# A change to a kernel

A Trainium2 kernel in Tile for eight cores. Each change is traced through the code before it is run; then its result is given, and at the end why.

## The inputs

From the reference program:

~~~python
kernel_name = 'mk_seq_postln_d2_jaxref_r8_37ae21'
~~~

The reference program's inputs, by name, type and shape, before any split over the cores:

~~~text
L0_attn_x: bfloat16 [4, 1024, 128]
L0_attn_t: bfloat16 [512, 128]
L0_ffn_w_shared_in: bfloat16 [128, 256]
L0_ffn_w_shared_out: bfloat16 [128, 128]
L0_ffn_w1_shared: bfloat16 [128, 256]
L0_ffn_w2: bfloat16 [8, 128, 128]
L0_ffn_w_gate: bfloat16 [128, 8]
L0_ffn_gate_bias: bfloat16 [8]
L1_attn_phazor: bfloat16 [128, 2]
L1_attn_phazor_init: bfloat16 [128, 2]
L1_attn_last_conv_re: bfloat16 [128]
L1_attn_last_conv_im: bfloat16 [128]
L1_ffn_w_shared_in: bfloat16 [128, 256]
L1_ffn_w_shared_out: bfloat16 [128, 128]
L1_ffn_w1_shared: bfloat16 [128, 256]
L1_ffn_w2: bfloat16 [8, 128, 128]
L1_ffn_w_gate: bfloat16 [128, 8]
L1_ffn_gate_bias: bfloat16 [8]
~~~

## The kernel

This version passes the check below.

~~~python
import concourse.bass as bass
from concourse import mybir
bf16 = mybir.dt.bfloat16
f16 = mybir.dt.float16
f32 = mybir.dt.float32
Alu = mybir.AluOpType
Act = mybir.ActivationFunctionType
X_AX = mybir.AxisListType.X
SH = ("core_a", "core_b", "hbm")
EPS = 1e-5
def input_shard_spec():
    return {"L0_attn_x": (None, None, SH), "L0_attn_t": (None, SH)}
def kernel(tc, ins, outs):
    from contextlib import ExitStack
    with ExitStack() as st:
        _body(tc, ins, outs, st)
def _body(tc, ins, outs, st):
    nc = tc.nc
    out = outs[0]
    V, A, Gp, PE = nc.vector, nc.scalar, nc.gpsimd, nc.tensor
    cst = st.enter_context(tc.sbuf_pool(name="cst", bufs=1))
    wk = st.enter_context(tc.sbuf_pool(name="wk", bufs=2))
    dr = st.enter_context(tc.tile_pool(name="dr", bufs=1, space=bass.MemoryType.DRAM))
    ps = st.enter_context(tc.psum_pool(name="ps", bufs=1))
    def bank(name, tag, bufs, dt=f32):
        return ps.tile([128, 512], dt, name=name, tag=tag, bufs=bufs)
    def big(name):
        return bank(name, "big", 3)
    def acc_bank(name):
        return bank(name, "acc", 4)
    def tr_bank(name, dt=f32):
        return bank(name, "tr", 1, dt)
    def warm(dst, n):
        for _ in range(n):
            PE.matmul(dst, ident[:], wsrc, start=True, stop=True)
    st.enter_context(
        tc.manual_schedule(
            engines={mybir.EngineType.PE, mybir.EngineType.Activation, mybir.EngineType.DVE, mybir.EngineType.Pool}
        )
    )
    x_in, t_in = ins["L0_attn_x"], ins["L0_attn_t"]
    X = cst.tile([128, 4, 8, 16], bf16, name="X")
    TT = cst.tile([128, 640, 16], bf16, name="TT")
    tpad = dr.tile([256, 16], bf16, name="tpad")
    zt = cst.tile([128, 16], bf16, name="zt")
    praw = cst.tile([128, 6], bf16, name="praw")
    V.memset(zt[:], 0.0)
    def skew_ap(base, row0, nrows):
        a = base[row0 : row0 + 1, :]
        return bass.AP(a.tensor, a.offset, [[16, 64], [1, nrows * 16]])
    def flat(t):
        return t.rearrange("p u c -> p (u c)")
    W = []
    for L in ("L0_ffn", "L1_ffn"):
        d = {}
        d["win"] = cst.tile([128, 256], bf16, name=L + "win")
        d["w1"] = cst.tile([128, 256], bf16, name=L + "w1")
        d["wout"] = cst.tile([128, 128], bf16, name=L + "wout")
        d["w2"] = cst.tile([128, 8, 128], bf16, name=L + "w2")
        d["wg"] = cst.tile([128, 8], bf16, name=L + "wg")
        d["gb"] = cst.tile([1, 8], bf16, name=L + "gb")
        W.append(d)
    def load_small(q, L, d):
        q.dma_start(out=d["wg"][:], in_=ins[L + "_w_gate"][:, :])
        q.dma_start(out=d["w1"][:], in_=ins[L + "_w1_shared"][:, :])
        q.dma_start(out=d["win"][:], in_=ins[L + "_w_shared_in"][:, :])
        q.dma_start(out=d["gb"][:], in_=ins[L + "_gate_bias"][:].unsqueeze(0))
        q.dma_start(out=d["wout"][:], in_=ins[L + "_w_shared_out"][:, :])
    def load_w2(q, L, d):
        q.dma_start(out=d["w2"][:], in_=ins[L + "_w2"][:, :, :].rearrange("e h c -> h e c"))
    nc.sync.dma_start(out=X[:].rearrange("p b i c -> p (b i) c"), in_=x_in[:, :, :].rearrange("b (i j) c -> j (b i) c", j=128))
    nc.scalar.dma_start(out=tpad[192:256, :], in_=t_in[0:64, :])
    nc.sync.dma_start(out=flat(TT[0:64, 128:320, :]), in_=skew_ap(t_in, 1, 192))
    nc.scalar.dma_start(out=tpad[64:192, :], in_=zt[:])
    nc.sync.dma_start(out=flat(TT[0:64, 320:448, :]), in_=skew_ap(t_in, 193, 128))
    nc.scalar.dma_start(out=praw[:, 0:2], in_=ins["L1_attn_phazor"][:, :])
    nc.sync.dma_start(out=flat(TT[0:64, 448:576, :]), in_=skew_ap(t_in, 321, 128))
    nc.scalar.dma_start(out=tpad[0:64, :], in_=t_in[448:512, :])
    nc.sync.dma_start(out=flat(TT[0:64, 64:128, :]), in_=skew_ap(tpad, 129, 64))
    nc.sync.dma_start(out=flat(TT[0:64, 576:640, :]), in_=skew_ap(tpad, 1, 64))
    load_w2(nc.sync, "L0_ffn", W[0])
    load_small(nc.sync, "L0_ffn", W[0])
    nc.sync.dma_start(out=praw[:, 2:4], in_=ins["L1_attn_phazor_init"][:, :])
    nc.sync.dma_start(out=praw[:, 4:5], in_=ins["L1_attn_last_conv_re"][:].unsqueeze(1))
    nc.sync.dma_start(out=praw[:, 5:6], in_=ins["L1_attn_last_conv_im"][:].unsqueeze(1))
    flip = cst.tile([128, 128], bf16, name="flip")
    identb = cst.tile([128, 128], bf16, name="identb")
    ident = cst.tile([128, 128], f16, name="ident")
    wsrc = X[:].rearrange("p b i c -> p (b i c)")[:, 0:224]
    nhalf = cst.tile([128, 2], f32, name="nhalf")
    half = cst.tile([128, 1], f32, name="half")
    ones = cst.tile([1, 128], bf16, name="ones")
    iota = cst.tile([128, 512], f32, name="iota")
    scr = cst.tile([128, 1], f32, name="scr")
    for t, base, step in ((flip, -127, 1), (identb, 0, -1)):
        Gp.memset(t[:], 0.0)
        Gp.affine_select(
            out=t[:], in_=t[:], compare_op=Alu.not_equal, fill=1.0, base=base, pattern=[[step, 128]], channel_multiplier=1
        )
    Gp.memset(nhalf[:], -0.5)
    Gp.memset(half[:], 0.5)
    Gp.memset(ones[:], 1.0)
    A.activation(out=scr[:], in_=zt[:, 0:1], func=Act.Exp)
    a2s = cst.tile([128, 8, 64], f16, name="a2s")
    a2d = cst.tile([128, 8, 4, 16], f16, name="a2d")
    Kall = cst.tile([128, 8, 2], f32, name="Kall")
    Ks = cst.tile([128, 2], f32, name="Ks")
    x4 = cst.tile([128, 4, 128], bf16, name="x4")
    fin = cst.tile([128, 8, 4, 128], bf16, name="fin")
    cc = st.enter_context(tc.collective(replica_groups=[list(range(8))], shared_outs=[a2d[:], Kall[:], fin[:]], sems=6))
    s_a2a, s_k, *s_f = cc.sems
    Gp.tensor_copy(ident[:], identb[:])
    Gp.iota(iota[:], pattern=[[1, 512]], base=0, channel_multiplier=0, allow_small_or_imprecise_dtypes=True)
    sel = cst.tile([128, 8, 9], f32, name="sel")
    Gp.memset(sel[:], 0.0)
    for q in range(8):
        c = q - 1 if q % 2 else 8
        Gp.memset(sel[:, q, c : c + 1], 1.0)
    pf = cst.tile([128, 6], f32, name="pf")
    sm = cst.tile([128, 48], f32, name="sm")
    UB = cst.tile([128, 3, 17], f32, name="UB")
    UA = cst.tile([128, 3, 33], f32, name="UA")
    rt = cst.tile([128, 512], f32, name="rt")
    tmp = cst.tile([128, 2, 16], f32, name="tmp")
    msel = cst.tile([128, 9], f32, name="msel")
    def col(i, n=1):
        return sm[:, i : i + n]
    def stt(o, a, s, b, op0=Alu.mult, op1=Alu.add):
        return V.scalar_tensor_tensor(out=o, in0=a, scalar=s, in1=b, op0=op0, op1=op1)
    def ts(o, a, s, op=Alu.mult):
        return V.tensor_scalar(out=o, in0=a, scalar1=s, scalar2=None, op0=op)
    def table_head():
        V.tensor_copy(pf[:, 0:2], praw[:, 0:2])
        V.memset(UB[:, 0:3, 0:1], 0.0)
        V.tensor_mul(col(8, 2), pf[:, 0:2], pf[:, 0:2])
        V.memset(UA[:, 0:3, 0:1], 0.0)
        V.tensor_add(col(0), col(8), col(9))
        V.memset(UB[:, 1, 0:1], 1.0)
        V.memset(UA[:, 1, 0:1], 1.0)
        Gp.tensor_tensor(out=col(1), in0=col(0), in1=half[:], op=Alu.pow)
    def table_base1():
        ts(col(3), col(1), -1.0)
        V.reciprocal(col(2), col(1))
        A.activation(out=col(6), in_=col(1), func=Act.Exp, scale=-1.0)
        A.activation(out=rt[:], in_=iota[:], func=Act.Exp, scale=col(3))
        A.activation(out=scr[:], in_=zt[:, 0:1], func=Act.Silu)
    def table_base2():
        ts(UB[:, 1:3, 1], pf[:, 0:2], col(2))
    def power_step(P, k):
        ts(tmp[:, :, 0:k], P[:, 1:3, 1 : k + 1], P[:, 1, k : k + 1])
        h = (k + 1) // 2
        ts(P[:, 0, k - h + 1 : k + 1], P[:, 2, k - h + 1 : k + 1], -1.0)
        stt(P[:, 1:3, k + 1 : 2 * k + 1], P[:, 0:2, 1 : k + 1], P[:, 2, k : k + 1], tmp[:, :, 0:k])
    XF = cst.tile([128, 4, 8, 16], bf16, name="XF")
    pxf = tr_bank("pxf")
    PE.matmul(pxf[:], flip[:], X[:].rearrange("p b i c -> p b (i c)"), start=True, stop=True)
    pc = acc_bank("pc")
    PE.matmul(
        pc[:].rearrange("p (c f) -> p f c", c=16),
        identb[:],
        X[:].rearrange("p b i c -> p (b i) c"),
        start=True,
        stop=False,
        skip_group_check=True,
    )
    def conv_copy(d):
        hi = 128 * d + 128 if d < 4 else 576
        V.tensor_copy(flat(TT[64:128, 128 * d : hi, :]), flat(TT[0:64, 128 * d + 64 : hi + 64, :]))
    def conv_mm(d, last=False):
        for c in range(16):
            PE.matmul(
                pc[:].rearrange("p (c b i) -> p c b i", c=16, b=4)[:, c, :, d:8],
                TT[:, 128 * d : 128 + 128 * d, c],
                XF[:, :, 0 : 8 - d, c],
                start=False,
                stop=(last and c == 15),
                skip_group_check=True,
            )
    V.memset(TT[0:64, 0:64, :], 0.0)
    V.memset(TT[64:128, 576:640, :], 0.0)
    pid = nc.vector.partition_id()
    V.tensor_copy(msel[:], sel[:, bass.ds(pid, 1), :].rearrange("p a b -> p (a b)"))
    xfv = XF[:].rearrange("p b i c -> p (b i c)")
    V.tensor_copy(xfv, pxf[:])
    conv_copy(1)
    conv_mm(1)
    conv_copy(2)
    conv_mm(2)
    table_head()
    conv_copy(3)
    conv_mm(3)
    table_base1()
    table_base2()
    conv_copy(0)
    conv_mm(0)
    power_step(UB, 1)
    conv_copy(4)
    conv_mm(4, True)
    power_step(UB, 2)
    power_step(UB, 4)
    power_step(UB, 8)
    V.tensor_copy(UA[:, 1:3, 1], UB[:, 1:3, 16])
    ts(UB[:, 0, 9:17], UB[:, 2, 9:17], -1.0)
    pcv = pc[:].rearrange("p (c f) -> p f c", c=16)
    a2v = a2s[:].rearrange("p h (i c) -> p (h i) c", c=16)
    A.copy(a2v, pcv)
    inc = cc.remote_dma_broadcast_einops(
        a2d[:].rearrange("p q i c -> p q (i c)"), a2s[:], remote_sem=s_a2a, rearrange="R p S f -> S p R f"
    )
    cc.wait_inc(s_a2a, inc, acquire=[a2d[:]])
    for nm in ("w2", "wg", "w1", "win", "gb", "wout"):
        t = W[1][nm]
        Gp.memset(t[:, 0, 0:1] if nm == "w2" else t[:, 0:1], 0.0)
    load_w2(nc.sync, "L1_ffn", W[1])
    load_small(nc.sync, "L1_ffn", W[1])
    for k in (1, 2, 4):
        power_step(UA, k)
    CS = cst.tile([128, 2, 512], f16, name="CS")
    PQ = cst.tile([128, 2, 512], f16, name="PQ")
    E = cst.tile([128, 2, 512], f16, name="E")
    M = cst.tile([128, 2, 2, 256], f32, name="M")
    def table_half(h):
        def v(t):
            return t.rearrange("p k (a b) -> p k a b", b=16)
        tk = slice(256 * h, 256 * h + 256)
        ar, ai = (UA[:, k, 16 * h : 16 * h + 16].unsqueeze(2).to_broadcast([128, 16, 16]) for k in (1, 2))
        for k in range(2):
            br, bi = (UB[:, k + q, 0:16].unsqueeze(1).to_broadcast([128, 16, 16]) for q in (1, 0))
            Gp.tensor_mul(v(M[:, 0])[:, k], ar, br)
            Gp.tensor_mul(v(M[:, 1])[:, k], ai, bi)
            Gp.tensor_add(CS[:, k, tk], M[:, 0, k, :], M[:, 1, k, :])
    def table_e(k):
        Gp.tensor_mul(E[:, k, :], CS[:, k, :], rt[:])
    phr, phim = pf[:, 2:3], pf[:, 3:4]
    Dg = cst.tile([128, 3, 128], f16, name="Dg")
    def table_k():
        Gp.tensor_copy(KM[:, 0, 0:2], Ak)
        Gp.tensor_scalar(out=KM[:, 1, 0:1], in0=Ak[:, 1:2], scalar1=-1.0, scalar2=None, op0=Alu.mult)
        Gp.tensor_copy(KM[:, 1, 1:2], Ak[:, 0:1])
        Gp.tensor_copy(KT[:, 0, 2:3], Bk[:, 0:1])
        Gp.tensor_scalar(out=KT[:, 1, 2:3], in0=Bk[:, 1:2], scalar1=-1.0, scalar2=None, op0=Alu.mult)
        Gp.tensor_scalar(out=ll[:, 1:2], in0=ll[:, 1:2], scalar1=-1.0, scalar2=None, op0=Alu.mult)
        Gp.tensor_tensor(out=KP[:, :, 8], in0=ll, in1=msel[:, 8:9].to_broadcast([128, 2]), op=Alu.mult)
    def table_pq():
        for k, (x, y) in enumerate(((0, 2), (1, 0))):
            q = big("pq")
            PE.matmul(q[:], Dg[:, 0, :], CS[:, k, :], start=True, stop=False)
            PE.matmul(q[:], Dg[:, 1 if k else 2, :], CS[:, 1 - k, :], start=False, stop=True)
            A.copy(PQ[:, k, :], q[:])
    lam, ll, l512, t512, Ak, Bk = col(12, 3), col(16, 2), col(20, 3), col(24, 3), col(28, 2), col(30, 2)
    KM = cst.tile([128, 2, 3], f32, name="KM")
    KT = cst.tile([128, 2, 3], f32, name="KT")
    KP = cst.tile([128, 2, 9], f32, name="KP")
    K = cst.tile([128, 2], f32, name="K")
    def cmul(o, p, wr, wi, t):
        return [lambda: ts(col(t, 2), p[:, 1:3], wr), lambda: stt(o, p[:, 0:2], wi, col(t, 2))]
    def ua_steps():
        q = []
        for k in (8, 16):
            a, b, c = (slice(1, k + 1), slice(k // 2 + 1, k + 1), slice(k + 1, 2 * k + 1))
            q += [
                lambda k=k, a=a: ts(tmp[:, :, 0:k], UA[:, 1:3, a], UA[:, 1, k : k + 1]),
                lambda b=b: ts(UA[:, 0, b], UA[:, 2, b], -1.0),
                lambda k=k, a=a, c=c: stt(UA[:, 1:3, c], UA[:, 0:2, a], UA[:, 2, k : k + 1], tmp[:, :, 0:k]),
            ]
        return q + [lambda: ts(UA[:, 0, 17:33], UA[:, 2, 17:33], -1.0)]
    fill = [
        *ua_steps(),
        lambda: V.tensor_copy(pf[:, 2:6], praw[:, 2:6]),
        lambda: ts(lam, UB[:, 0:3, 1], col(6)),
        lambda: ts(t512, UA[:, 0:3, 32], col(6)),
        lambda: ts(l512, t512, rt[:, 511:512]),
        *cmul(ll, lam, pf[:, 4:5], pf[:, 5:6], 34),
        *cmul(Ak, t512, phr, phim, 36),
        *cmul(Bk, l512, ll[:, 0:1], ll[:, 1:2], 38),
    ]
    def gap(n=1):
        for _ in range(n):
            if fill:
                fill.pop(0)()
    class Stats:
        def __init__(self, views):
            self.views, self.n = views, len(views)
            self.mv = wk.tile([128, 2, 2], f32, name="mv", tag="mv", bufs=6)
            self.rs = wk.tile([128, 2], f32, name="rs", tag="rs", bufs=6)
            self.ve = wk.tile([128, 2], f32, name="ve", tag="ve", bufs=6)
            self.bs = []
        def bn(self):
            for v in self.views:
                bs = wk.tile([128, 6], f32, name="bs", tag="bs", bufs=8)
                V.bn_stats(out=bs[:], in_=v)
                self.bs.append(bs)
        def ag(self):
            for i, bs in enumerate(self.bs):
                V.bn_aggr(out=self.mv[:, i, :], in_=bs[:])
        def fin(self):
            n = self.n
            ts(self.ve[:, 0:n], self.mv[:, 0:n, 1], EPS, Alu.add)
            Gp.tensor_tensor(out=self.rs[:, 0:n], in0=self.ve[:, 0:n], in1=nhalf[:, 0:n], op=Alu.pow)
        def __getitem__(self, i):
            if i >= self.n:
                raise IndexError
            return self.views[i], self.mv[:, i, 0:1], self.rs[:, i : i + 1]
    def ln_stats(views):
        a, b = Stats(views[0:2]), Stats(views[2:4])
        a.bn()
        gap()
        a.ag()
        gap()
        a.fin()
        b.bn()
        gap()
        b.ag()
        gap()
        b.fin()
        return a, b
    def ln_norm(s, o, on_act=False):
        v, m, r = s
        if on_act:
            nb = wk.tile([128, 1], f32, name="nb", tag="nb", bufs=5)
            stt(nb[:], m, -1.0, r, op1=Alu.mult)
            A.activation(out=o, in_=v, func=Act.Identity, scale=r, bias=nb[:])
        else:
            V.tensor_scalar(out=o, in0=v, scalar1=m, scalar2=r, op0=Alu.subtract, op1=Alu.mult)
    def tr_tile():
        b = tr_bank("tr")
        return b[:, 0:256].bitcast(f16), b[:, 288:512]
    def tr_half(xn, h, pt):
        for i in (2 * h, 2 * h + 1):
            PE.transpose(pt[:, 128 * i : 128 * i + 128], xn[:, i, :], ident[:])
    def transpose_half(xn, xT, h, pt):
        tk = slice(256 * h, 256 * h + 256)
        tr_half(xn, h, pt)
        A.copy(xT[:, tk], pt[:, tk])
    def tiles(t):
        return [t[:, i, :] for i in range(4)]
    class Ffn:
        def __init__(self, xn, xT, w):
            self.xn, self.xT, self.w = xn, xT, w
            self.hs, self.p = [], []
            self.m8, self.D, self.Mk, self.wd = (
                wk.tile([128, 4, 8], dt, name=nm, tag=nm) for nm, dt in (("m8", f32), ("D", f32), ("Mk", f32), ("wd", f16))
            )
            self.acc, self.zs, self.zw = [None] * 4, [None] * 4, [None] * 4
        def up_mm(self, p, h, c):
            tk = slice(256 * h, 256 * h + 256)
            for k, nm in enumerate(("w1", "win")):
                PE.matmul(p[:, 256 * k : 256 * k + 256], self.w[nm][:, c : c + 128], self.xT[:, tk], start=True, stop=True)
        def up_a(self, h):
            pl, pa = acc_bank("pl")[:, 0:16].rearrange("p (i e) -> p i e", e=8), big("pa")
            for i in range(2):
                PE.matmul(pl[:, i, :], ones[:], self.w["gb"][:], start=True, stop=False)
                PE.matmul(
                    pl[:, i, :],
                    self.xT[:, 256 * h + 128 * i : 256 * h + 128 * i + 128],
                    self.w["wg"][:],
                    start=False,
                    stop=True,
                )
            self.up_mm(pa, h, 0)
            sg = wk.tile([128, 512], f16, name="sg", tag="sg")
            A.activation(out=sg[:], in_=pa[:], func=Act.Silu)
            self.p.append([sg, pl])
        def up_b(self, h):
            pb = acc_bank("pb")
            self.up_mm(pb, h, 128)
            self.p[h].append(pb)
        def gate(self, h):
            hd = wk.tile([128, 2, 256], f16, name="hd", tag="hd")
            sg, _, pb = self.p[h]
            V.tensor_tensor(out=hd[:].rearrange("p k t -> p (k t)"), in0=pb[:], in1=sg[:], op=Alu.mult)
            self.hs.append(hd)
        def top(self, h):
            pl, t2, b2 = self.p[h][1], slice(2 * h, 2 * h + 2), [128, 2, 8]
            m8 = self.m8
            return [
                lambda: V.max(out=m8[:, 2 * h, :], in_=pl[:, 0, :]),
                lambda: V.max(out=m8[:, 2 * h + 1, :], in_=pl[:, 1, :]),
                lambda: V.tensor_tensor(
                    out=self.D[:, t2, :], in0=pl, in1=m8[:, t2, 0:1].to_broadcast(b2), op=Alu.subtract
                ),
                lambda: V.tensor_tensor(out=self.Mk[:, t2, :], in0=pl, in1=m8[:, t2, 1:2].to_broadcast(b2), op=Alu.is_ge),
            ]
        def route(self):
            def g(name, n=8):
                return wk.tile([128, 4, n], f32, name=name, tag=name)
            Th, dn, Ex, Wm, sx, rx = g("Th"), g("dn"), g("Ex"), g("Wm"), g("sx", 1), g("rx", 1)
            A.activation(out=Th[:], in_=self.D[:], func=Act.Tanh, scale=0.5)
            return [
                lambda: V.tensor_scalar(out=dn[:], in0=Th[:], scalar1=-1.0, scalar2=1.0, op0=Alu.mult, op1=Alu.add),
                lambda: V.reciprocal(dn[:], dn[:]),
                lambda: stt(Ex[:], Th[:], 1.0, dn[:], op0=Alu.add, op1=Alu.mult),
                lambda: V.tensor_reduce(out=sx[:, :, 0], in_=Ex[:], axis=X_AX, op=Alu.add),
                lambda: V.tensor_tensor(out=Wm[:], in0=Ex[:], in1=self.Mk[:], op=Alu.mult),
                lambda: V.reciprocal(rx[:], sx[:]),
                lambda: V.tensor_tensor(out=self.wd[:], in0=Wm[:], in1=rx[:].to_broadcast([128, 4, 8]), op=Alu.mult),
            ]
        def down(self, i, direct=()):
            h, j = divmod(i, 2)
            self.zs[i] = []
            for k in range(2):
                zs = wk.tile([128, 128, 4], bf16, name="zs", tag="zs", bufs=8)
                z = big("z")
                PE.matmul(
                    z[:], self.hs[h][:, 0, 128 * j : 128 * j + 128], self.w["w2"][:, 4 * k : 4 * k + 4, :], start=True, stop=True
                )
                zv = z[:].rearrange("p (e c) -> p e c", e=4)
                if k in direct:
                    self.zs[i].append(zv.rearrange("p e c -> p c e"))
                else:
                    A.copy(zs[:].rearrange("p c e -> p e c"), zv)
                    self.zs[i].append(zs[:])
            self.zw[i] = [None, None]
        def weigh(self, i, k, eng=V):
            zw = wk.tile([128, 128, 4], bf16, name="zw", tag="zw", bufs=8)
            wd = self.wd[:, i, 4 * k : 4 * k + 4]
            eng.tensor_tensor(
                out=zw[:], in0=self.zs[i][k], in1=wd.unsqueeze(1).to_broadcast([128, 128, 4]), op=Alu.mult
            )
            self.zw[i][k] = zw
        def summ(self, i):
            h, j = divmod(i, 2)
            a = acc_bank("acc")[:, 0:128]
            PE.matmul(a, self.hs[h][:, 1, 128 * j : 128 * j + 128], self.w["wout"][:], start=True, stop=False)
            PE.matmul(a, ident[:], self.xn[:, i, :], start=False, stop=False)
            for e in range(8):
                PE.matmul(a, ident[:], self.zw[i][e // 4][:, :, e % 4], start=False, stop=(e == 7))
            self.acc[i] = a
    def ffn_mid(f, xn, xT, sA, sB, tr):
        pt, wr = tr
        for i in range(2):
            ln_norm(sA[i], xn[:, i, :])
        transpose_half(xn, xT, 0, pt)
        f.up_a(0)
        for i in range(2):
            ln_norm(sB[i], xn[:, 2 + i, :])
        tr_half(xn, 1, pt)
        f.up_b(0)
        ra = f.top(0)
        ra[0]()
        ra[1]()
        V.tensor_copy(xT[:, 256:512], pt[:, 256:512])
        ra[2]()
        ra[3]()
        f.gate(0)
        f.up_a(1)
        f.up_b(1)
        f.down(0)
        for u in f.top(1):
            u()
            gap()
        f.gate(1)
        for u in f.route():
            u()
            gap()
        f.down(1)
    def ffn_back(f, xo, wr, side=(), mid=lambda: None, done=lambda i: None):
        st_ = [None] * 4
        def weigh(i, k):
            f.weigh(i, k, Gp if (i, k) in side else V)
        def acc(i):
            f.summ(i)
            st_[i] = Stats([f.acc[i]])
        weigh(0, 0)
        weigh(0, 1)
        f.down(2)
        warm(wr, 2)
        acc(0)
        weigh(1, 0)
        weigh(1, 1)
        f.down(3)
        acc(1)
        st_[0].bn()
        weigh(2, 0)
        st_[0].ag()
        gap()
        weigh(2, 1)
        acc(2)
        st_[0].fin()
        st_[1].bn()
        weigh(3, 0)
        st_[1].ag()
        weigh(3, 1)
        acc(3)
        ln_norm(st_[0][0], xo[0], True)
        done(0)
        st_[1].fin()
        st_[2].bn()
        gap()
        st_[2].ag()
        gap()
        st_[2].fin()
        ln_norm(st_[1][0], xo[1], True)
        done(1)
        mid()
        st_[3].bn()
        gap()
        st_[3].ag()
        gap()
        st_[3].fin()
        ln_norm(st_[2][0], xo[2], False)
        done(2)
        return st_[3]
    x1 = cst.tile([128, 4, 128], f16, name="x1")
    x1T = cst.tile([128, 512], f16, name="x1T")
    x2 = cst.tile([128, 4, 128], f16, name="x2")
    x2T = cst.tile([128, 512], f16, name="x2T")
    def q3(t):
        return t.rearrange("p (q c) -> p q c", c=16)
    a2v = [a2d[:, :, i, :] for i in range(4)]
    tr = tr_tile()
    warm(tr[1], 28)
    f = Ffn(x1, x1T, W[0])
    sA, sB = ln_stats(a2v)
    table_half(0)
    ffn_mid(f, x1, x1T, sA, sB, tr)
    table_half(1)
    tr2 = []
    def mid():
        tr2.extend(tr_tile())
        transpose_half(x2, x2T, 0, tr2[0])
        warm(tr2[1], 2)
    s3 = ffn_back(f, tiles(x2), tr[1], (), mid)
    pt, wr = tr2
    AA = cst.tile([128, 2, 512], f16, name="AA")
    G = cst.tile([128, 2, 512], f16, name="G")
    Y = cst.tile([128, 2, 512], f16, name="Y")
    def rotate(h):
        tk = slice(256 * h, 256 * h + 256)
        V.tensor_tensor(out=AA[:, :, tk], in0=CS[:, :, tk], in1=x2T[:, tk].unsqueeze(1).to_broadcast([128, 2, 256]), op=Alu.mult)
    def scan(h, k):
        tk = slice(256 * h, 256 * h + 256)
        V.tensor_tensor_scan(
            out=G[:, k, tk],
            data0=col(6).to_broadcast([128, 256]),
            data1=AA[:, k, tk],
            initial=(G[:, k, 255:256] if h else 0.0),
            op0=Alu.mult,
            op1=Alu.add,
        )
    def back(h):
        tk = slice(256 * h, 256 * h + 256)
        V.tensor_mul(Y[:, :, tk], G[:, :, tk], PQ[:, :, tk])
    for k, c in enumerate((phr, phim)):
        A.activation(out=Dg[:, k, :], in_=ident[:], func=Act.Copy, scale=c)
    A.activation(out=Dg[:, 2, :], in_=Dg[:, 1, :], func=Act.Copy, scale=-1.0)
    rotate(0)
    ln_norm(s3[0], x2[:, 3, :])
    transpose_half(x2, x2T, 1, pt)
    table_pq()
    table_k()
    for k in range(2):
        table_e(k)
    acc3 = [acc_bank("l1acc")[:, 0:128] for i in range(4)]
    def tv(t, i):
        h, j = divmod(i, 2)
        return t[:, 256 * h + j : 256 * h + 256 : 2]
    def acc_y(h):
        for i in (2 * h, 2 * h + 1):
            for k in range(2):
                PE.matmul(acc3[i], tv(Y[:, k, :], i), ident[:], start=False, stop=False)
    for i, a in enumerate(acc3):
        PE.matmul(a, tv(x2T, i), ident[:], start=True, stop=False)
    warm(wr, 10)
    scan(0, 0)
    scan(0, 1)
    rotate(1)
    scan(1, 0)
    scan(1, 1)
    V.tensor_tensor(
        out=KT[:, :, 0:2], in0=KM[:, :, 0:2], in1=G[:, :, 511].unsqueeze(1).to_broadcast([128, 2, 2]), op=Alu.mult
    )
    back(0)
    V.tensor_reduce(out=Ks[:], in_=KT[:], axis=X_AX, op=Alu.add)
    inc = cc.remote_dma_broadcast_einops(Kall[:], Ks[:], remote_sem=s_k, repeat="R p f -> S p R f")
    cc.wait_inc(s_k, inc, acquire=[Kall[:]])
    back(1)
    acc_y(0)
    acc_y(1)
    warm(wr, 4)
    V.tensor_tensor(
        out=KP[:, :, 0:8],
        in0=Kall[:].rearrange("p r f -> p f r"),
        in1=msel[:, 0:8].unsqueeze(1).to_broadcast([128, 2, 8]),
        op=Alu.mult,
    )
    V.tensor_reduce(out=K[:], in_=KP[:], axis=X_AX, op=Alu.add)
    dK = cst.tile([128, 2, 128], f16, name="dK")
    for k in range(2):
        ts(dK[:, k, :], ident[:], K[:, k : k + 1])
    x3 = cst.tile([128, 4, 128], f16, name="x3")
    x3T = cst.tile([128, 512], f16, name="x3T")
    tr = tr_tile()
    for i, a in enumerate(acc3):
        for k in range(2):
            PE.matmul(a, tv(E[:, k, :], i), dK[:, k, :], start=False, stop=(k == 1))
    warm(tr[1], 14)
    f = Ffn(x3, x3T, W[1])
    sA, sB = ln_stats(acc3)
    ffn_mid(f, x3, x3T, sA, sB, tr)
    ov = out[:, :, :].rearrange("b s c -> (b s c)").rearrange("(r h p f) -> p r h f", r=8, h=2, p=128)
    def send(i):
        inc = cc.remote_dma_broadcast_einops(fin[:, :, i, :], x4[:, i, :], remote_sem=s_f[i], repeat="R p f -> S p R f")
        cc.wait_inc(s_f[i], inc, acquire=[fin[:, :, i, :]])
        if i % 2:
            nc.sync.dma_start(
                out=ov[:, :, i // 2, :], in_=fin[:, :, i - 1 : i + 1, :].rearrange("p r i c -> p r (i c)")
            )
    s3 = ffn_back(f, tiles(x4), tr[1], ((1, 1), (2, 1)), done=send)
    ln_norm(s3[0], x4[:, 3, :])
    send(3)
~~~

## The check

Each version is built for the chip and then run in the instruction-level simulator with its race detector on. The run must end, and the outputs must be finite and agree with the reference within bounds. A version can fail by a data race, a semaphore race, a deadlock, NaN or inf, wrong values, a read of memory that it has not written, or a refusal by the build. The simulator fills memory that was never written with NaN and refuses most reads of bytes that still belong to an earlier tile. Tile gives a tile its slot at its first write; tiles of one tag take their slots in the order in which the code first writes them, while other ready work may be reordered; a deadlock over slots is found when the kernel is built. The race detector takes semaphore waits and drains, with what follows from them, as order. Queue order serves between TensorE's matmuls and transposes, except in the row-tile case below; on another engine it does not order a compute instruction's write after an earlier compute instruction's read, whatever the distance. It also counts as data races, when nothing orders them, two engines on one PSUM bank and 32-partition quadrant, reads included; two matmuls from different row tiles of one tiling mode into one bank and quadrant; and two Pool instructions in which different Q7 cores both read or both write the same 16 partitions, the cores being counted from each operand's start partition. A wait on an engine's compute instruction covers its earlier compute instructions. Most reads of SBUF or PSUM bytes last written under another tensor's name are refused, padding included.

## Change 1, to the kernel above

~~~diff
--- before.py
+++ after.py
@@ -265,12 +265,12 @@
             ]
         return q + [lambda: ts(UA[:, 0, 17:33], UA[:, 2, 17:33], -1.0)]
     fill = [
-        *ua_steps(),
         lambda: V.tensor_copy(pf[:, 2:6], praw[:, 2:6]),
         lambda: ts(lam, UB[:, 0:3, 1], col(6)),
+        *ua_steps(),
+        *cmul(ll, lam, pf[:, 4:5], pf[:, 5:6], 34),
         lambda: ts(t512, UA[:, 0:3, 32], col(6)),
         lambda: ts(l512, t512, rt[:, 511:512]),
-        *cmul(ll, lam, pf[:, 4:5], pf[:, 5:6], 34),
         *cmul(Ak, t512, phr, phim, 36),
         *cmul(Bk, l512, ll[:, 0:1], ll[:, 1:2], 38),
     ]
@@ -337,27 +337,30 @@
     class Ffn:
         def __init__(self, xn, xT, w):
             self.xn, self.xT, self.w = xn, xT, w
-            self.hs, self.p = [], []
-            self.m8, self.D, self.Mk, self.wd = (
-                wk.tile([128, 4, 8], dt, name=nm, tag=nm) for nm, dt in (("m8", f32), ("D", f32), ("Mk", f32), ("wd", f16))
-            )
+            self.hs, self.p, self.g = [], [], []
             self.acc, self.zs, self.zw = [None] * 4, [None] * 4, [None] * 4
         def up_mm(self, p, h, c):
             tk = slice(256 * h, 256 * h + 256)
             for k, nm in enumerate(("w1", "win")):
                 PE.matmul(p[:, 256 * k : 256 * k + 256], self.w[nm][:, c : c + 128], self.xT[:, tk], start=True, stop=True)
-        def up_a(self, h):
-            pl, pa = acc_bank("pl")[:, 0:16].rearrange("p (i e) -> p i e", e=8), big("pa")
+        def bias(self):
+            pl = acc_bank("pl")[:, 0:16].rearrange("p (i e) -> p i e", e=8)
+            PE.matmul(
+                pl, ones[:], self.w["gb"][:].unsqueeze(1).to_broadcast([1, 2, 8]), start=True, stop=False, skip_group_check=True
+            )
+            return pl
+        def up_a(self, h, pl):
+            pa = big("pa")
+            self.up_mm(pa, h, 0)
             for i in range(2):
-                PE.matmul(pl[:, i, :], ones[:], self.w["gb"][:], start=True, stop=False)
                 PE.matmul(
                     pl[:, i, :],
                     self.xT[:, 256 * h + 128 * i : 256 * h + 128 * i + 128],
                     self.w["wg"][:],
                     start=False,
                     stop=True,
+                    skip_group_check=True,
                 )
-            self.up_mm(pa, h, 0)
             sg = wk.tile([128, 512], f16, name="sg", tag="sg")
             A.activation(out=sg[:], in_=pa[:], func=Act.Silu)
             self.p.append([sg, pl])
@@ -370,31 +373,31 @@
             sg, _, pb = self.p[h]
             V.tensor_tensor(out=hd[:].rearrange("p k t -> p (k t)"), in0=pb[:], in1=sg[:], op=Alu.mult)
             self.hs.append(hd)
-        def top(self, h):
-            pl, t2, b2 = self.p[h][1], slice(2 * h, 2 * h + 2), [128, 2, 8]
-            m8 = self.m8
-            return [
-                lambda: V.max(out=m8[:, 2 * h, :], in_=pl[:, 0, :]),
-                lambda: V.max(out=m8[:, 2 * h + 1, :], in_=pl[:, 1, :]),
-                lambda: V.tensor_tensor(
-                    out=self.D[:, t2, :], in0=pl, in1=m8[:, t2, 0:1].to_broadcast(b2), op=Alu.subtract
-                ),
-                lambda: V.tensor_tensor(out=self.Mk[:, t2, :], in0=pl, in1=m8[:, t2, 1:2].to_broadcast(b2), op=Alu.is_ge),
+        def route(self, h):
+            def g(name, n=8, dt=f32):
+                return wk.tile([128, 2, n], dt, name=name, tag=name, bufs=3)
+            m8, D, Th, dn, Ex, Mk, Wm = (g(n) for n in ("m8", "D", "Th", "dn", "Ex", "Mk", "Wm"))
+            sx, rx, wd = g("sx", 1), g("rx", 1), g("wd", 8, f16)
+            self.g.append(wd)
+            pl, b2 = self.p[h][1], [128, 2, 8]
+            first = [
+                lambda: V.max(out=m8[:, 0, :], in_=pl[:, 0, :]),
+                lambda: V.max(out=m8[:, 1, :], in_=pl[:, 1, :]),
+                lambda: V.tensor_tensor(out=D[:], in0=pl, in1=m8[:, :, 0:1].to_broadcast(b2), op=Alu.subtract),
+                lambda: V.tensor_tensor(out=Mk[:], in0=pl, in1=m8[:, :, 1:2].to_broadcast(b2), op=Alu.is_ge),
             ]
-        def route(self):
-            def g(name, n=8):
-                return wk.tile([128, 4, n], f32, name=name, tag=name)
-            Th, dn, Ex, Wm, sx, rx = g("Th"), g("dn"), g("Ex"), g("Wm"), g("sx", 1), g("rx", 1)
-            A.activation(out=Th[:], in_=self.D[:], func=Act.Tanh, scale=0.5)
-            return [
+            def tanh():
+                A.activation(out=Th[:], in_=D[:], func=Act.Tanh, scale=0.5)
+            second = [
                 lambda: V.tensor_scalar(out=dn[:], in0=Th[:], scalar1=-1.0, scalar2=1.0, op0=Alu.mult, op1=Alu.add),
                 lambda: V.reciprocal(dn[:], dn[:]),
                 lambda: stt(Ex[:], Th[:], 1.0, dn[:], op0=Alu.add, op1=Alu.mult),
                 lambda: V.tensor_reduce(out=sx[:, :, 0], in_=Ex[:], axis=X_AX, op=Alu.add),
-                lambda: V.tensor_tensor(out=Wm[:], in0=Ex[:], in1=self.Mk[:], op=Alu.mult),
+                lambda: V.tensor_tensor(out=Wm[:], in0=Ex[:], in1=Mk[:], op=Alu.mult),
                 lambda: V.reciprocal(rx[:], sx[:]),
-                lambda: V.tensor_tensor(out=self.wd[:], in0=Wm[:], in1=rx[:].to_broadcast([128, 4, 8]), op=Alu.mult),
+                lambda: V.tensor_tensor(out=wd[:], in0=Wm[:], in1=rx[:].to_broadcast(b2), op=Alu.mult),
             ]
+            return first, tanh, second
         def down(self, i, direct=()):
             h, j = divmod(i, 2)
             self.zs[i] = []
@@ -413,7 +416,7 @@
             self.zw[i] = [None, None]
         def weigh(self, i, k, eng=V):
             zw = wk.tile([128, 128, 4], bf16, name="zw", tag="zw", bufs=8)
-            wd = self.wd[:, i, 4 * k : 4 * k + 4]
+            wd = self.g[i // 2][:, i % 2, 4 * k : 4 * k + 4]
             eng.tensor_tensor(
                 out=zw[:], in0=self.zs[i][k], in1=wd.unsqueeze(1).to_broadcast([128, 128, 4]), op=Alu.mult
             )
@@ -426,35 +429,46 @@
             for e in range(8):
                 PE.matmul(a, ident[:], self.zw[i][e // 4][:, :, e % 4], start=False, stop=(e == 7))
             self.acc[i] = a
+    def zip_emit(a, b):
+        a, b = list(a), list(b)
+        while a or b:
+            for q in (a, b):
+                if q:
+                    q.pop(0)()
+                else:
+                    gap()
     def ffn_mid(f, xn, xT, sA, sB, tr):
         pt, wr = tr
+        pl = f.bias()
         for i in range(2):
             ln_norm(sA[i], xn[:, i, :])
         transpose_half(xn, xT, 0, pt)
-        f.up_a(0)
+        f.up_a(0, pl)
         for i in range(2):
             ln_norm(sB[i], xn[:, 2 + i, :])
+        gap(4)
         tr_half(xn, 1, pt)
         f.up_b(0)
-        ra = f.top(0)
+        ra, ta, sa = f.route(0)
         ra[0]()
         ra[1]()
         V.tensor_copy(xT[:, 256:512], pt[:, 256:512])
         ra[2]()
         ra[3]()
+        ta()
+        gap()
         f.gate(0)
-        f.up_a(1)
+        f.up_a(1, f.bias())
         f.up_b(1)
         f.down(0)
-        for u in f.top(1):
-            u()
-            gap()
+        rb, tb, sb = f.route(1)
+        zip_emit(sa, rb)
+        tb()
         f.gate(1)
-        for u in f.route():
-            u()
-            gap()
-        f.down(1)
-    def ffn_back(f, xo, wr, side=(), mid=lambda: None, done=lambda i: None):
+        for i in range(1, 4):
+            f.down(i)
+        return sb
+    def ffn_back(f, sb, xo, wr, side=(), mid=lambda: None, done=lambda i: None):
         st_ = [None] * 4
         def weigh(i, k):
             f.weigh(i, k, Gp if (i, k) in side else V)
@@ -462,37 +476,40 @@
             f.summ(i)
             st_[i] = Stats([f.acc[i]])
         weigh(0, 0)
+        sb[0]()
         weigh(0, 1)
-        f.down(2)
-        warm(wr, 2)
         acc(0)
+        sb[1]()
         weigh(1, 0)
+        sb[2]()
         weigh(1, 1)
-        f.down(3)
         acc(1)
+        for u in sb[3:]:
+            u()
+            gap()
         st_[0].bn()
         weigh(2, 0)
         st_[0].ag()
         gap()
+        st_[0].fin()
         weigh(2, 1)
         acc(2)
-        st_[0].fin()
         st_[1].bn()
         weigh(3, 0)
         st_[1].ag()
+        gap()
+        st_[1].fin()
         weigh(3, 1)
         acc(3)
         ln_norm(st_[0][0], xo[0], True)
         done(0)
-        st_[1].fin()
         st_[2].bn()
         gap()
         st_[2].ag()
-        gap()
-        st_[2].fin()
         ln_norm(st_[1][0], xo[1], True)
         done(1)
         mid()
+        st_[2].fin()
         st_[3].bn()
         gap()
         st_[3].ag()
@@ -513,14 +530,14 @@
     f = Ffn(x1, x1T, W[0])
     sA, sB = ln_stats(a2v)
     table_half(0)
-    ffn_mid(f, x1, x1T, sA, sB, tr)
+    sb = ffn_mid(f, x1, x1T, sA, sB, tr)
     table_half(1)
     tr2 = []
     def mid():
         tr2.extend(tr_tile())
         transpose_half(x2, x2T, 0, tr2[0])
         warm(tr2[1], 2)
-    s3 = ffn_back(f, tiles(x2), tr[1], (), mid)
+    s3 = ffn_back(f, sb, tiles(x2), tr[1], (), mid)
     pt, wr = tr2
     AA = cst.tile([128, 2, 512], f16, name="AA")
     G = cst.tile([128, 2, 512], f16, name="G")
@@ -544,8 +561,8 @@
     for k, c in enumerate((phr, phim)):
         A.activation(out=Dg[:, k, :], in_=ident[:], func=Act.Copy, scale=c)
     A.activation(out=Dg[:, 2, :], in_=Dg[:, 1, :], func=Act.Copy, scale=-1.0)
+    ln_norm(s3[0], x2[:, 3, :])
     rotate(0)
-    ln_norm(s3[0], x2[:, 3, :])
     transpose_half(x2, x2T, 1, pt)
     table_pq()
     table_k()
@@ -597,7 +614,7 @@
     warm(tr[1], 14)
     f = Ffn(x3, x3T, W[1])
     sA, sB = ln_stats(acc3)
-    ffn_mid(f, x3, x3T, sA, sB, tr)
+    sb = ffn_mid(f, x3, x3T, sA, sB, tr)
     ov = out[:, :, :].rearrange("b s c -> (b s c)").rearrange("(r h p f) -> p r h f", r=8, h=2, p=128)
     def send(i):
         inc = cc.remote_dma_broadcast_einops(fin[:, :, i, :], x4[:, i, :], remote_sem=s_f[i], repeat="R p f -> S p R f")
@@ -606,6 +623,6 @@
             nc.sync.dma_start(
                 out=ov[:, :, i // 2, :], in_=fin[:, :, i - 1 : i + 1, :].rearrange("p r i c -> p r (i c)")
             )
-    s3 = ffn_back(f, tiles(x4), tr[1], ((1, 1), (2, 1)), done=send)
+    s3 = ffn_back(f, sb, tiles(x4), tr[1], (), done=send)
     ln_norm(s3[0], x4[:, 3, :])
     send(3)
~~~

### Trace

1. The diff, in order.
   - `fill`: the `pf[:, 2:6]` copy and `lam` move ahead of `*ua_steps()`, and `cmul(ll…)` moves ahead of `t512`. Touches UA, UB, pf, sm.
   - `Ffn.__init__`: drops m8, D, Mk, wd and adds the list `self.g`.
   - `bias`: one matmul writes the 16 columns of a new "acc" tile. `up_a` takes that `pl`, runs `up_mm` first, then accumulates the gate.
   - `top` and `route` become `route(h)` with [128, 2, n] tiles, `bufs=3` per tag.
   - `weigh` reads `self.g[i // 2]`. `zip_emit` is new.
   - `ffn_mid`: early `bias`, `gap(4)`, split routing, `down(2)` and `down(3)` moved in, returns `sb`.
   - `ffn_back`: takes `sb`, loses two `down` calls and `warm(wr, 2)`, shifts the `fin` calls.
   - Callers: `sb` is passed on, `side` becomes empty, and `ln_norm(s3[0], x2[:, 3, :])` precedes `rotate(0)`.

2. The `fill` list, counted after the change.
   - Entry 1 is the copy to `pf[:, 2:6]`; entry 2 is `lam`.
   - Entry 3 is `ts(tmp[:, :, 0:8], UA[:, 1:3, 1:9], UA[:, 1, 8:9])`.
   - Entry 4 is `ts(UA[:, 0, 5:9], UA[:, 2, 5:9], -1.0)`.
   - Entry 5 is the k=8 `stt`, which writes `UA[:, 1:3, 9:17]`.
   - Entries 6 to 8 are the k=16 step, writing `UA[:, 1:3, 17:33]` last; entry 9 writes `UA[:, 0, 17:33]`.
   - Entries 10-11 are ll, 12 t512, 13 l512, 14-15 Ak, 16-17 Bk.
   - Within the list every producer precedes its reader: t512 reads UA column 32 after entries 8 and 9, and ll reads lam and pf after entries 1 and 2.

3. Readers outside the list: how many entries are out when each is issued? The first code that calls `gap` is `sA, sB = ln_stats(a2v)`. Its body has `a.bn()`, `gap()`, `a.ag()`, `gap()`, `a.fin()`, `b.bn()`, `gap()`, `b.ag()`, `gap()`, `b.fin()`. That is four gaps of one entry each, so entries 1 to 4 are issued and entry 5 is not.

4. The next line is `table_half(0)`. It takes `UA[:, k, 16 * h : 16 * h + 16]` for k in (1, 2), which at h=0 is columns 0 to 15 of rows 1 and 2. Who has written those columns?
   - Column 0 comes from the memsets in `table_head`.
   - Column 1 comes from `V.tensor_copy(UA[:, 1:3, 1], UB[:, 1:3, 16])`.
   - `power_step(UA, 1)` writes column 2, k=2 writes columns 3-4, and k=4 writes columns 5-8.
   - Columns 9 to 15 come only from entry 5.

   In the old order entries 1, 2 and 3 were the k=8 step, so its `stt` left at the third gap, ahead of `table_half(0)`. Now it leaves at the fifth, which is the first call of `gap(4)` inside `ffn_mid`, after `table_half(0)`.

5. Could Tile still run entry 5 first? Dependencies come from the order in which the code emits accesses. The Pool reads are emitted before the Vector write, so the edge between them is write-after-read: entry 5 waits for `Gp.tensor_mul`, not the reverse. No schedule that respects the edge supplies columns 9 to 15. UA is a `cst` tile with `bufs=1`, already given its slot by the memset of column 0, and no earlier tile is seen in its bytes. Those bytes were never written, so they hold the simulator's NaN.

6. Where the NaN goes. With `b=16`, UA column a feeds CS tokens 16a to 16a+15, so columns 9 to 15 cover tokens 144 to 255. `Gp.tensor_mul(v(M[:, 0])[:, k], ar, br)` makes NaN in M, and `Gp.tensor_add(CS[:, k, tk], …)` carries it into CS for both k. Nothing recomputes h=0. `rotate(0)` multiplies CS by x2T into AA. The scan then carries NaN through G from token 144 on. `E` and `PQ` also read CS. The `KT` product with `G[:, :, 511]` sends it to every core. This is met on every schedule.

7. `table_half(1)` reads UA columns 16 to 31. Before it, the layer 0 `ffn_mid` gives `gap(4)` (entries 5-8), one gap after `ta()` (entry 9), and gaps in `zip_emit`. There sa has 7 entries and rb has 4, so three gaps fall on the short side and issue entries 10-12. Column 16 is written by entry 5 and columns 17-32 by entry 8, so this second half is written in time. In `ffn_back`, four gaps follow `sb[3:]`, enough for entries 13-16, and the gap after `st_[0].ag()` issues entry 17, before `table_k` and the Dg activations.

8. `bias`: are its operands legal? The stationary operand is `ones` [1, 128] and the moving one is `gb` as [1, 2, 8] with a zero step. The output is 16 contiguous fp32 columns of one bank. The Trainium skill's PSUM page says a `first_mm` matmul clears the bank's bits and sets those it writes, and later flagless matmuls add there. Both gate matmuls use `start=False` on columns 0-7 and 8-15, so each adds to its bias.

9. "acc" slots: can the early `bias` deadlock? In layer 0, pc holds one of four slots; pl0, pb0 and pl1 take the rest, and pb1 follows pc. In layer 1 all four slots hold `acc3`, so pl0 waits for `ln_norm(sA[0], …)`, emitted after it. That Vector op needs only stats and matmuls ahead of `bias` on the TensorE queue. TensorE waits on Vector, and Vector on nothing behind `bias`, so there is no cycle.

10. "big", "zs" and "zw": the eight z tiles pass through three banks, each freed by an `A.copy` into one of 8 zs slots. Layer 0 needs exactly 8, and the layer 1 reuse follows weighs already issued. `tb()` waits for D from `rb[2]`, which Vector emits inside `zip_emit` ahead of it. `sa` waits for `ta()`, ahead of Silu 1 on ScalarE. `down(2)` and `down(3)` read `hs[1]`, appended by `gate(1)`. No cycle appears.

11. Routing tiles: two per tag per layer against `bufs=3`; the fourth wd reuses the first, last read by `weigh(1, 1)` of layer 0. `sb[6]` writes the second wd before `weigh(2, 0)`. The `ln_norm` swap with `rotate(0)` is harmless: `rotate(0)` reads x2T 0:256 while `ln_norm` writes x2 tile 3.

12. Weighing. The buffers, slots and new matmul hold up. The reordered `fill` does not: `table_half(0)` reads `UA[:, 1:3, 9:16]` before its only writer is emitted. Since the tile already owns its slot and no earlier tile is seen there, the expected sign is NaN, appearing first in M and CS and then in the outputs. The cause is a read of unwritten bytes, so a report under that name is the nearest alternative. The forecast is failure by NaN on the way.

Verdict before the run: it produces NaN or inf (chance of passing: 3 in 100).

### Result

The version read memory that it had not written, or went out of bounds.

~~~text
concourse.bass_interp.WorkerFailure: Worker process crashed during simulation: 1 (exit code 1), 2 (exit code 1), 3 (exit code 1), 4 (exit code 1), 5 (exit code 1), 6 (exit code 1), 7 (exit code 1), 8 (exit code 1)
Worker 1 raised RuntimeError: Attempt to read data for sbuf tensor UA_188 (id: 40) accessed memory that's partially uninitialized
(The other workers' errors are in this exception's `raised`, and on stderr.)
~~~

## Trying a fix

Step 4 found this: `UA_188`, "partially uninitialized", is `UA`, whose columns 9 to 15 `table_half(0)` reads while their writer is entry 5 and only four gaps precede. The repair must bring that `stt` within those four; the moved `*ua_steps()` line is the fault.

~~~diff
--- before.py
+++ after.py
@@ -266,7 +266,7 @@
         return q + [lambda: ts(UA[:, 0, 17:33], UA[:, 2, 17:33], -1.0)]
     fill = [
+        *ua_steps(),
         lambda: V.tensor_copy(pf[:, 2:6], praw[:, 2:6]),
         lambda: ts(lam, UB[:, 0:3, 1], col(6)),
-        *ua_steps(),
         *cmul(ll, lam, pf[:, 4:5], pf[:, 5:6], 34),
         lambda: ts(t512, UA[:, 0:3, 32], col(6)),
~~~

The k=8 `stt` becomes entry 3, issued at the third gap of `ln_stats`, so columns 9 to 15 are written before `table_half(0)`. The k=16 `stt` is entry 6, ahead of `table_half(1)`. The list keeps 17 entries, and 12 gaps before `table_half(1)` plus five in `ffn_back` empty it before `table_k`. `lam` and `pf` still precede `ll`. What remains is a race or value fault in the new routing or `bias` that the crash hid. Chance of passing: 90 in 100.

The patched version passed the check.

The pass confirms that the k=8 `stt` as entry 3 supplies the columns in time; the patched version was not run on a chip. It cures the fault and gives up the early places of the `pf` copy and `lam`. "The repair must bring that `stt` within those four" is too strict: by the code a fifth `gap()` ahead of `table_half(0)` would also issue entry 5 in time. No race or value fault showed in the routing or `bias`.

## Why change 1 failed

The rule that decides the case is that most reads, that of `Gp.tensor_mul` among them, may not meet unwritten memory; it comes from the check and the message. Before the change these lines were protected by the place of `*ua_steps()` at the head of `fill`: its third entry left at the third gap of `ln_stats`. By the code's order a chip would multiply leftover SBUF bytes into `CS`, so it would be harmed too (not run).

The trace in hindsight. The trace found the right cause but not the form of failure: the forecast expected NaN, while the simulator refused the read itself. Steps 3 and 4 decided it, and their counts hold. Step 12 is false in "the expected sign is NaN, appearing first in M and CS": the run stopped at the refused read, before any such value was reported. Step 6's "This is met on every schedule" falls with it for the NaN; what is met is the refused read. The patched version keeps the new `bias`, slots and routing and passes, so steps 8 to 11 agree with the check's result; the failing run alone did not settle them.

To carry over. When a change reorders a list of deferred steps emitted one per `gap()`, count the gaps before each outside reader and check that the writer of every column it reads has already been emitted. If it has not and nothing else has written those bytes, expect this check, for most reads, to refuse the read before NaN can spread; if an older value of the same tile stands there, the reader takes that value instead.
